# A change to a kernel

A Trainium2 kernel in Tile for eight cores. Each change is traced through the code before it is run; then its result is given, and at the end why.

## The inputs

From the reference program:

~~~python
kernel_name = 'mk_recurrent_d1_jaxref_r4_f56dfe'
_drawn_inputs = setup_float32
def setup_float32(seed: int=0):
    np.random.seed(seed)
    _w = jnp.asarray
    def _L0_attn_setup():
        import jax, jax.numpy as jnp
        import numpy as np
        HEADS = 16
        key = jax.random.key(0)
        ks = jax.random.split(key, 5)
        B, T, D = (2, 512, 512)
        s = 0.02
        return {'x': jax.random.normal(ks[0], (B, T, D), dtype=jnp.float32), 'Wq': jax.random.normal(ks[1], (D, D), dtype=jnp.float32) * s, 'Wk': jax.random.normal(ks[2], (D, D), dtype=jnp.float32) * s, 'Wv': jax.random.normal(ks[3], (D, D), dtype=jnp.float32) * s, 'Wo': jax.random.normal(ks[4], (D, D), dtype=jnp.float32) * s}
    _L0_attn_in = _L0_attn_setup()
    def _L0_ffn_setup():
        import jax, jax.numpy as jnp
        import numpy as np
        LN_EPS = 1e-05
        Q_EPS = 1e-05
        def ternary_quantize(w):
            scale = jnp.mean(jnp.abs(w))
            return jnp.clip(jnp.round(w / (scale + Q_EPS)), -1.0, 1.0)
        def layernorm(x, gamma, beta):
            mu = jnp.mean(x, axis=-1, keepdims=True)
            var = jnp.mean(jnp.square(x - mu), axis=-1, keepdims=True)
            return (x - mu) * jax.lax.rsqrt(var + LN_EPS) * gamma + beta
        key = jax.random.key(0)
        k_x, k_w = jax.random.split(key)
        B, S, D_IN, D_OUT = (4, 512, 512, 512)
        x = jax.random.normal(k_x, (B, S, D_IN), dtype=jnp.float32)
        std = np.sqrt(2.0 / D_OUT).astype(np.float32)
        weight = jax.random.normal(k_w, (D_OUT, D_IN), dtype=jnp.float32) * std
        bias = jnp.zeros((D_OUT,), dtype=jnp.float32)
        ln_gamma = jnp.ones((D_IN,), dtype=jnp.float32)
        ln_beta = jnp.zeros((D_IN,), dtype=jnp.float32)
        return {'x': x, 'weight': weight, 'bias': bias, 'ln_gamma': ln_gamma, 'ln_beta': ln_beta}
    _L0_ffn_in = _L0_ffn_setup()
    _d = {'L0_attn_x': _L0_attn_in['x'], 'L0_attn_Wq': _L0_attn_in['Wq'], 'L0_attn_Wk': _L0_attn_in['Wk'], 'L0_attn_Wv': _L0_attn_in['Wv'], 'L0_attn_Wo': _L0_attn_in['Wo'], 'L0_ffn_weight': _L0_ffn_in['weight'], 'L0_ffn_bias': _L0_ffn_in['bias'], 'L0_ffn_ln_gamma': _L0_ffn_in['ln_gamma'], 'L0_ffn_ln_beta': _L0_ffn_in['ln_beta']}
    _x0 = _d['L0_attn_x']
    _d['L0_attn_x'] = jax.random.normal(jax.random.fold_in(jax.random.key(0), 1), (2, 2048, 512), dtype=_x0.dtype)
    del _x0
    return _d
def setup_float32(seed=0):
    import zlib
    import numpy as np
    out = dict(_drawn_inputs(seed))
    spreads = {'L0_ffn_bias': (0.0, 0.8), 'L0_ffn_ln_gamma': (1.0, 0.6), 'L0_ffn_ln_beta': (0.0, 0.8)}
    factors = {'L0_attn_Wq': 8.0, 'L0_attn_Wk': 8.0}
    for name, (base, spread) in spreads.items():
        noise = np.random.default_rng([zlib.crc32(name.encode()), seed]).standard_normal(out[name].shape)
        drawn = base * np.exp(spread * noise) if base else spread * noise
        out[name] = jnp.asarray(drawn.astype(out[name].dtype))
    for name, factor in factors.items():
        out[name] = (out[name] * factor).astype(out[name].dtype)
    return out
def setup_inputs():
    return {k: jnp.asarray(v).astype(jnp.bfloat16) for k, v in setup_float32(0).items()}
~~~

## The kernel

This version passes the check below.

~~~python
from concourse import bass, mybir
ACT = mybir.ActivationFunctionType
OP = mybir.AluOpType
BF = mybir.dt.bfloat16
F32 = mybir.dt.float32
ENG = mybir.EngineType
N_CORES = 8
GROUPS = [list(range(N_CORES))]
T = 2048
D = 512
P = 128
NT = T // P
DH = 32
CW = 48
VW = 4 * CW
SCALE = 1.0 / (T ** 0.5)
EPS = 1e-5
CHUNKS = [(0, 256), (256, 512), (768, 512), (1280, 512), (1792, 256)]
OWN_TILES = [[0, 4], [1], [2], [3]]
ACT_EVAC = (0, 1)
BG = 0.42
DIRECT = (3, 4)
def input_shard_spec():
    eight = ("core_a", "core_b", "hbm")
    return {
        "L0_attn_x": ("core_a", None, None),
        "L0_attn_Wq": (None, eight),
        "L0_attn_Wk": (None, eight),
        "L0_attn_Wv": (None, eight),
    }
def kernel(tc, ins, outs):
    nc = tc.nc
    x, out = ins["L0_attn_x"], outs[0]
    pid = nc.sync.partition_id()
    grp = nc.sync.snap(pid % 4)
    with (
        tc.sbuf_pool(name="const", bufs=1) as cst,
        tc.sbuf_pool(name="data", bufs=1) as dat,
        tc.sbuf_pool(name="work", bufs=2) as wrk,
        tc.sbuf_pool(name="probs", bufs=10) as prb,
        tc.sbuf_pool(name="gpl", bufs=3) as gpl,
        tc.sbuf_pool(name="hold", bufs=3) as hld,
        tc.psum_pool(name="ps_s", bufs=2) as ps_s,
        tc.psum_pool(name="ps_a", bufs=1) as ps_a,
        tc.psum_pool(name="ps_m", bufs=2) as ps_m,
    ):
        def bank(shape, dt, name):
            return ps_m.tile(shape, dt, name=name, tag="bank")
        def evac(on_act, dst, src):
            if on_act:
                nc.scalar.copy(dst, src)
            else:
                nc.vector.tensor_copy(dst, src)
        def own_of(i):
            k = next(k for k, m in enumerate(OWN_TILES) if i in m)
            r0 = sum(CHUNKS[m][1] // 4 for m in OWN_TILES[k] if m < i)
            return k, r0, CHUNKS[i][1] // 4
        xown = [dat.tile([P, D], BF, name=f"xown{k}") for k in range(4)]
        ends = x[:, :, :].rearrange("o (q r) d -> (o q) r d", r=256)[0:8:7, bass.ds(grp * 64, 64), :]
        nc.sync.dma_start(out=xown[0][:], in_=ends)
        for i in (1, 2, 3):
            t0, w = CHUNKS[i]
            src = x[0:1, t0:t0 + w, :][:, bass.ds(grp * P, P), :].rearrange("o p d -> (o p) d")
            nc.sync.dma_start(out=xown[i][:], in_=src)
        wsb = {}
        for name in ("Wk", "Wq", "Wv"):
            w = cst.tile([P, 4, 64], BF, name=f"w_{name}")
            nc.scalar.dma_start(out=w[:], in_=ins[f"L0_attn_{name}"][:, :].rearrange("(k p) c -> p k c", p=P))
            wsb[name] = w
        fw = cst.tile([P, 4, D], BF, name="fw")
        nc.sync.dma_start(out=fw[:], in_=ins["L0_ffn_weight"][:, :].rearrange("(k p) c -> p k c", p=P))
        wo = cst.tile([P, 4, D], BF, name="wo")
        gb = cst.tile([8, P], BF, name="gb")
        brow = cst.tile([1, D], BF, name="brow")
        def late_loads():
            nc.sync.dma_start(out=gb[0:4, :], in_=ins["L0_ffn_ln_gamma"][:].rearrange("(k p) -> k p", p=P))
            nc.sync.dma_start(out=gb[4:8, :], in_=ins["L0_ffn_ln_beta"][:].rearrange("(k p) -> k p", p=P))
            nc.sync.dma_start(out=brow[:], in_=ins["L0_ffn_bias"][:].rearrange("(o d) -> o d", o=1))
            nc.sync.dma_start(out=wo[:], in_=ins["L0_attn_Wo"][:, :].rearrange("(k p) c -> p k c", p=P))
        half = cst.tile([P, 4], F32, name="half")
        nc.gpsimd.memset(half[:], -0.5)
        idn = cst.tile([P, P], BF, name="idn")
        nc.gpsimd.memset(idn[:], 1.0)
        nc.gpsimd.affine_select(out=idn[:], in_=idn[:], pattern=[[-1, P]], base=0, channel_multiplier=1,
                                compare_op=OP.is_equal, fill=0.0)
        ones = cst.tile([1, P], BF, name="ones")
        nc.vector.memset(ones[:], 1.0)
        warm = cst.tile([1, 1], F32, name="warm")
        nc.scalar.activation(warm[:], half[0:1, 0:1], ACT.Exp)
        V = cst.tile([P, NT, VW], BF, name="V")
        fil = cst.tile([P, D], BF, name="fil")
        nc.vector.memset(fil[:], 0.0)
        hm = cst.tile([P, 2], F32, name="hm")
        nc.gpsimd.memset(hm[:], 0.0)
        for h in range(2):
            for b in range(2):
                nc.gpsimd.memset(hm[64 * b + 32 * h:64 * b + 32 * h + 32, h:h + 1], 1.0)
        ones_f = cst.tile([P, P], F32, name="ones_f")
        hot = cst.tile([P, 80], BF, name="hot")
        ind = cst.tile([64, NT], BF, name="ind")
        def late_constants():
            nc.vector.memset(V[:].rearrange("p j (c e) -> p (j c) e", e=CW)[:, :, DH:CW], 1.0)
            nc.gpsimd.memset(ones_f[:], 1.0)
            nc.gpsimd.memset(hot[:], 0.0)
            nc.gpsimd.memset(hot[:, 15:48:32], 1.0)
            nc.gpsimd.memset(ind[:], 1.0)
            for m in (0, 32):
                d = ind[m:m + 32, :]
                nc.gpsimd.affine_select(out=d, in_=d, pattern=[[-1, NT]], base=-1, channel_multiplier=1,
                                        compare_op=OP.is_ge, fill=0.0)
        def spin(n):
            ps = bank([P, D], F32, "spin")
            for _ in range(n):
                nc.tensor.matmul(ps[:], lhsT=fil[:, 0:P], rhs=fil[:], start=True, stop=True)
        stt = [cst.tile([P, 6], F32, name=f"st{k}") for k in range(4)]
        mv = [cst.tile([P, 2], F32, name=f"mv{k}") for k in range(4)]
        rs = [cst.tile([P, 1], F32, name=f"rs{k}") for k in range(4)]
        xn = [dat.tile([P, D], BF, name=f"xn{k}") for k in range(4)]
        xoT = [dat.tile([P, 4, P], BF, name=f"xoT{k}") for k in range(4)]
        def stats(k):
            nc.vector.bn_stats(stt[k][:], xown[k][:])
            nc.vector.bn_aggr(mv[k][:], stt[k][:])
            nc.vector.tensor_scalar_add(rs[k][:], mv[k][:, 1:2], EPS)
            nc.gpsimd.tensor_tensor(rs[k][:], rs[k][:], half[:, 0:1], op=OP.pow)
        def norm(k):
            nc.vector.tensor_scalar(xn[k][:], xown[k][:], mv[k][:, 0:1], rs[k][:, 0:1], OP.subtract, OP.mult)
        def tr_own(k):
            tp = bank([P, 4, P], BF, "tp")
            for d in range(4):
                nc.tensor.transpose(tp[:, d, :], xn[k][:, d * P:(d + 1) * P], idn[:])
            yield 0.3
            evac(True, xoT[k][:], tp[:])
        xg = [dat.tile([P, N_CORES, 4, w // 4], BF, name=f"xg{i}") for i, (t0, w) in enumerate(CHUNKS)]
        def share(i):
            k, r0, n = own_of(i)
            with tc.collective(replica_groups=GROUPS, shared_outs=[xg[i][:]], sems=1) as cc:
                (s,) = cc.sems
                inc = cc.remote_dma_broadcast_einops(xg[i][:], xoT[k][:, :, r0:r0 + n], remote_sem=s,
                                                     repeat="R p k f -> S p R k f")
                cc.wait_inc(s, inc, acquire=[xg[i][:]])
        qT, kT = {}, {}
        def proj_kq(i, name):
            t0, w = CHUNKS[i]
            ps = bank([P, 4, w // 4], F32, "proj")
            for k in range(4):
                for b in range(2):
                    nc.tensor.matmul(ps[64 * b:64 * b + 64, :, :], lhsT=wsb[name][:, k, :],
                                     rhs=xg[i][:, 4 * b:4 * b + 4, k, :], start=k == 0, stop=k == 3,
                                     tile_position=(0, 64 * b), skip_group_check=True)
                yield w * 0.00055
            src = ps[:].rearrange("p g f -> p (g f)")
            if name == "Wk":
                kT[i] = dat.tile([P, w], BF, name=f"k{i}")
                evac(i in ACT_EVAC, kT[i][:], src)
            else:
                qT[i] = [dat.tile([P, w], BF, name=f"q{i}{h}") for h in range(2)]
                for h in range(2):
                    nc.vector.tensor_scalar(qT[i][h][:], src, hm[:, h:h + 1], None, OP.mult)
        def proj_v(i, part=0):
            t0, w = CHUNKS[i]
            n = w // 4
            per = P // n
            ps = bank([P, 2, 2, 64], F32, "vps")
            for a in range(2):
                for b in range(2):
                    for k in range(4):
                        for u in range(per):
                            g = (2 * part + a) * per + u
                            nc.tensor.matmul(ps[u * n:(u + 1) * n, a, b, :], lhsT=xg[i][:, 4 * b + g, k, :],
                                             rhs=wsb["Wv"][:, k, :], start=k == 0, stop=k == 3,
                                             tile_position=(0, u * n), skip_group_check=True)
                    yield 0.16
            j = t0 // P + 2 * part
            dst = V[:, j:j + 2, :].rearrange("p j (c e) -> p (j c) e", e=CW)[:, :, 0:DH]
            nc.vector.tensor_scalar_mul(dst, ps[:].rearrange("p a b (h e) -> p (a b h) e", e=DH), 0.5)
        def key_tile(j):
            for i, (t0, w) in enumerate(CHUNKS):
                if t0 <= j * P < t0 + w:
                    return i, (j * P - t0) // P
        mine = [dat.tile([P, 2, w], BF, name=f"mine{i}") for i, (t0, w) in enumerate(CHUNKS)]
        acc, probs, held, onorm = {}, {}, {}, {}
        def make_bins(i):
            t0, w = CHUNKS[i]
            segs = [(j, max(0, j * P - t0), w - max(0, j * P - t0)) for j in range((t0 + w) // P)]
            first = segs[:1]
            diag = [s for s in segs[1:] if s[0] * P >= t0]
            full = [s for s in segs[1:] if s[0] * P < t0]
            bins = []
            for s in first + diag + full:
                for b in bins:
                    if sum(q[2] for q in b) + s[2] <= 512:
                        b.append(s)
                        break
                else:
                    bins.append([s])
            return bins
        BINS = [make_bins(i) for i in range(len(CHUNKS))]
        def scores(i, q, h):
            t0, w = CHUNKS[i]
            b = BINS[i][q]
            sc = ps_s.tile([P, 2, 512], F32, name="sc")
            at = 0
            for (j, off, n) in b:
                kp, ka = key_tile(j)
                for c in range(2):
                    r = slice(64 * c, 64 * c + 64)
                    nc.tensor.matmul(sc[:, c, at:at + n], lhsT=kT[kp][r, ka * P:(ka + 1) * P],
                                     rhs=qT[i][h][r, off:off + n], start=True, stop=True, tile_position=(64 * c, 0))
                at += n
            pt = prb.tile([P, 2, 512], BF, name="pt")
            nc.scalar.activation(pt[:, :, 0:at], sc[:, :, 0:at], ACT.Exp, scale=SCALE)
            at = 0
            for (j, off, n) in b:
                if j * P >= t0:
                    d = pt[:, :, at:at + P]
                    nc.gpsimd.affine_select(out=d, in_=d, pattern=[[0, 2], [1, P]], base=0,
                                            channel_multiplier=-1, compare_op=OP.is_ge, fill=1.0)
                at += n
            probs[i, q, h] = pt
        def masked(dst, i, a, start):
            j = CHUNKS[i][0] // P + a
            nc.tensor.matmul(dst, lhsT=ind[:, j:j + 1].broadcast_to([64, P]), rhs=vtot[:], start=start, stop=True,
                             skip_group_check=True)
        def values(i, q, h):
            t0, w = CHUNKS[i]
            b = BINS[i][q]
            nb = w // 256
            first = q == 0 and h == 0
            last = q == len(BINS[i]) - 1 and h == 1
            if first:
                acc[i] = ps_a.tile([P, 2, 512], F32, name="acc")
            pt = probs.pop((i, q, h))
            if last and i in DIRECT:
                for a in range(w // P):
                    masked(acc[i][:, a // 2, (a % 2) * VW:(a % 2 + 1) * VW], i, a, False)
            fresh = set(range(nb)) if first else set()
            at = 0
            for z, (j, off, n) in enumerate(b):
                for bt in range(2):
                    c = 2 * bt + h
                    for a in range(off // P, w // P):
                        c0 = (a % 2) * VW + c * CW
                        s0 = at + a * P - off
                        nc.tensor.matmul(acc[i][:, a // 2, c0:c0 + CW], lhsT=pt[:, bt, s0:s0 + P],
                                         rhs=V[:, j, c * CW:(c + 1) * CW], start=a // 2 in fresh,
                                         stop=last and z == len(b) - 1, skip_group_check=True)
                        fresh.discard(a // 2)
                at += n
            if last:
                if i in DIRECT:
                    normalise(i, acc.pop(i)[:, 0:nb, 0:2 * VW])
                else:
                    hd = hld.tile([P, 2, 2 * VW], F32, name="held")
                    nc.vector.tensor_copy(hd[:, 0:nb, :], acc.pop(i)[:, 0:nb, 0:2 * VW])
                    held[i] = hd
        def add_masked(i):
            nb = CHUNKS[i][1] // 256
            h = held.pop(i)
            for z in range(nb):
                ps = bank([P, 2 * VW], F32, "mps")
                for a in range(2):
                    masked(ps[:, a * VW:(a + 1) * VW], i, 2 * z + a, True)
                yield 0.2
                nc.vector.tensor_tensor(h[:, z, :], h[:, z, :], ps[:], OP.add)
            normalise(i, h[:, 0:nb, :])
        def normalise(i, src):
            t0, w = CHUNKS[i]
            nb = w // 256
            s = src.rearrange("p z (c e) -> p z c e", e=CW)
            rec = wrk.tile([P, 2, 8], F32, name="rec")
            nc.vector.reciprocal(rec[:, 0:nb, :].unsqueeze(3), s[:, :, :, DH:DH + 1])
            o = wrk.tile([P, 4, 2, 2, 64], BF, name="o")
            for z in range(nb):
                ot = o[:, 2 * z:2 * z + 2, :, :, :].rearrange("p a b u e -> p (a b) u e")
                nc.vector.tensor_tensor(ot[:, :, 0, :].rearrange("p c (h e) -> p c h e", e=DH),
                                        s[:, z, :, 0:DH].rearrange("p (c h) e -> p c h e", h=2),
                                        rec[:, z, :].rearrange("p (c h) -> p c h", h=2).unsqueeze(3)
                                        .broadcast_to([P, 4, 2, DH]), OP.mult)
            oo = o[:, 0:w // P, :, :, :].rearrange("p a b u e -> p (a b) u e")
            nc.vector.tensor_copy(oo[:, :, 1, :], oo[:, :, 0, :])
            onorm[i] = o
        recvs = {}
        def swap(i):
            t0, w = CHUNKS[i]
            n = w // 4
            o = onorm.pop(i)
            tp = bank([P, 2, w], BF, "tp")
            for a in range(w // P):
                for b in range(2):
                    nc.tensor.transpose(tp[:, b, a * P:(a + 1) * P], o[:, a, b, :, :].rearrange("p u e -> p (u e)"), idn[:])
                yield 0.16
            nc.vector.tensor_copy(mine[i][:], tp[:])
            recv = dat.tile([P, N_CORES, n], BF, name=f"recv{i}")
            with tc.collective(replica_groups=GROUPS, shared_outs=[recv[:]], sems=1) as cc:
                (s,) = cc.sems
                send = mine[i][:].rearrange("p b (g f) -> p (b g) f", f=n)
                inc = cc.remote_dma_broadcast_einops(recv[:], send, remote_sem=s, rearrange="R p S f -> S p R f")
                cc.wait_inc(s, inc, acquire=[recv[:]])
            recvs[i] = recv
        vtot = cst.tile([64, VW], BF, name="vtot")
        def tile_sums():
            ps = bank([64, VW], F32, "vs")
            for j in range(NT):
                nc.tensor.matmul(ps[:], lhsT=hot[:, 15 - j:79 - j], rhs=V[:, j, :], start=j == 0, stop=j == NT - 1)
                if j % 4 == 3:
                    yield 0.4
            nc.vector.tensor_copy(vtot[:], ps[:])
            nc.vector.tensor_tensor(vtot[32:64, :], ps[32:64, :], vtot[32:64, :], OP.subtract)
        wqT = cst.tile([P, 4, D], BF, name="wqT")
        wgT = cst.tile([P, 4, D], BF, name="wgT")
        gbT = cst.tile([P, 8], F32, name="gbT")
        betaB = cst.tile([P, 4, P], BF, name="betaB")
        bias2 = cst.tile([P, D], F32, name="bias2")
        wqn = cst.tile([P, 4, D], BF, name="wqn")
        tot = cst.tile([P, 1], F32, name="tot")
        cc2 = cst.tile([P, 4], F32, name="cc2")
        fwf = fw[:].rearrange("p k c -> p (k c)")
        def weight_sum():
            junk = cst.tile([P, 4 * D], BF, name="junk")
            nc.scalar.activation(junk[:], fwf, ACT.Abs, accum_out=tot[:])
        def quantize():
            ps = bank([P, 1], F32, "totp")
            nc.tensor.matmul(ps[:], lhsT=ones_f[:], rhs=tot[:], start=True, stop=True)
            tg = bank([P, 8], BF, "tg")
            nc.tensor.transpose(tg[:], gb[:], idn[0:8, 0:8])
            yield 0.2
            thr = cst.tile([P, 2], F32, name="thr")
            c = 0.5 / (D * D)
            nc.vector.tensor_scalar(thr[:, 0:1], ps[:], c, 0.5 * EPS, OP.mult, OP.add)
            nc.vector.tensor_scalar(thr[:, 1:2], ps[:], -c, -0.5 * EPS, OP.mult, OP.add)
            lo = cst.tile([P, 4 * D], BF, name="lo")
            nc.vector.tensor_scalar(lo[:], fwf, thr[:, 1:2], None, OP.is_lt)
            wqf = wqn[:].rearrange("p k c -> p (k c)")
            nc.vector.tensor_scalar(wqf, fwf, thr[:, 0:1], None, OP.is_gt)
            nc.vector.tensor_tensor(wqf, wqf, lo[:], OP.subtract)
            nc.vector.tensor_copy(gbT[:], tg[:])
            nc.vector.tensor_copy(betaB[:], gbT[:, 4:8].unsqueeze(2).broadcast_to([P, 4, P]))
            den = cst.tile([P, 4], F32, name="den2")
            for k in range(4):
                nc.vector.tensor_scalar(den[:, k:k + 1], mv[k][:, 1:2], 1.0 + EPS, EPS * EPS, OP.mult, OP.add)
            nc.vector.reciprocal(den[:], den[:])
            for k in range(4):
                nc.vector.scalar_tensor_tensor(cc2[:, k:k + 1], mv[k][:, 1:2], EPS, den[:, k:k + 1],
                                               op0=OP.add, op1=OP.mult)
            root = cst.tile([P, 4], F32, name="root")
            nc.gpsimd.memset(root[:], 0.5)
            nc.gpsimd.tensor_tensor(cc2[:], cc2[:], root[:], op=OP.pow)
        def quant_tr(k0):
            tp = bank([P, 2, D], BF, "tp")
            for k in range(2):
                for a in range(4):
                    nc.tensor.transpose(tp[:, k, a * P:(a + 1) * P], wqn[:, a, (k0 + k) * P:(k0 + k + 1) * P], idn[:])
                yield 0.3
            nc.vector.tensor_copy(wqT[:, k0:k0 + 2, :], tp[:])
            for k in range(k0, k0 + 2):
                nc.vector.tensor_scalar(wgT[:, k, :], wqT[:, k, :], gbT[:, k:k + 1], None, OP.mult)
        def gate_bias():
            ps = bank([P, D], F32, "bps")
            nc.tensor.matmul(ps[:], lhsT=ones[:], rhs=brow[:], start=True, stop=False)
            for k in range(4):
                nc.tensor.matmul(ps[:], lhsT=betaB[:, k, :], rhs=wqT[:, k, :], start=False, stop=k == 3)
                yield 0.27
            nc.vector.tensor_copy(bias2[:], ps[:])
        gate = [cst.tile([P, D], F32, name=f"gate{k}") for k in range(4)]
        def make_gate(a):
            ps = bank([P, D], F32, "hps")
            for k in range(4):
                nc.tensor.matmul(ps[:], lhsT=xoT[a][:, k, :], rhs=wgT[:, k, :], start=k == 0, stop=k == 3)
                yield 0.27
            h = wrk.tile([P, D], F32, name="h")
            nc.vector.scalar_tensor_tensor(h[:], ps[:], cc2[:, a:a + 1], bias2[:], op0=OP.mult, op1=OP.add)
            th = wrk.tile([P, D], F32, name="th")
            nc.scalar.activation(th[:], h[:], ACT.Tanh, scale=0.5)
            nc.vector.scalar_tensor_tensor(gate[a][:], th[:], 1.0, h[:], op0=OP.add, op1=OP.mult)
        def deliver(i):
            t0, w = CHUNKS[i]
            own, r0, n = own_of(i)
            rows = slice(r0, r0 + n)
            recv = recvs.pop(i)
            ps = [bank([P, D], F32, "ops") for u in range(2)]
            for k in range(4):
                for u in range(2):
                    r = slice(64 * u, 64 * u + 64)
                    nc.tensor.matmul(ps[u][rows, :], lhsT=recv[r, 2 * k + u, :], rhs=wo[r, k, :], start=k == 0,
                                     stop=k == 3, tile_position=(64 * u, r0), skip_group_check=True)
                yield 0.27
            sg = wrk.tile([P, D], F32, name="sg")
            nc.vector.tensor_copy(sg[rows, :], ps[0][rows, :])
            nc.vector.tensor_tensor(sg[rows, :], ps[1][rows, :], sg[rows, :], OP.add)
            nc.vector.tensor_tensor(sg[rows, :], sg[rows, :], gate[own][rows, :], OP.mult)
            fin = wrk.tile([P, D], BF, name="fin")
            nc.vector.tensor_tensor(fin[rows, :], sg[rows, :], xown[own][rows, :], OP.add)
            got = gpl.tile([P, N_CORES, D], BF, name="got")
            with tc.collective(replica_groups=GROUPS, shared_outs=[got[rows, :, :]], sems=1) as cc:
                (s,) = cc.sems
                inc = cc.remote_dma_broadcast_einops(got[rows, :, :], fin[rows, :], remote_sem=s,
                                                     repeat="R p f -> S p R f")
                cc.wait_inc(s, inc, acquire=[got[rows, :, :]])
            for b in range(2):
                dst = out[b, t0:t0 + w, :].rearrange("(g i) d -> i g d", g=4)
                nc.sync.dma_start(out=dst, in_=got[rows, 4 * b:4 * b + 4, :])
        order = [(i, q) for i in range(len(CHUNKS)) for q in range(len(BINS[i]))]
        u0 = [2 * order.index((i, 0)) for i in range(len(CHUNKS))]
        tasks, done, state = [], set(), {"now": 0, "budget": 0.0, "cur": None}
        def task(name, at, f, *a):
            tasks.append((name, at, f, a))
        def call(f):
            f()
            return iter(())
        def step():
            if state["cur"] is None:
                for t in tasks:
                    if t[1] <= state["now"]:
                        tasks.remove(t)
                        state["cur"] = (t[0], t[2](*t[3]))
                        break
                else:
                    return False
            name, gen = state["cur"]
            try:
                state["budget"] -= next(gen)
            except StopIteration:
                done.add(name)
                state["cur"] = None
            return True
        def background():
            state["budget"] = min(state["budget"] + BG, BG)
            while state["budget"] > 0 and step():
                pass
        def finished(*names):
            for n in names:
                while n not in done:
                    if state["cur"] is None:
                        t = next(t for t in tasks if t[0] == n)
                        tasks.remove(t)
                        state["cur"] = (t[0], t[2](*t[3]))
                    step()
        def run(*gens):
            for g in gens:
                for _ in g:
                    pass
        task("v1", 2, proj_v, 1, 0)
        task("v1b", 2, proj_v, 1, 1)
        task("g1", 2, make_gate, 1)
        task("k2", 2, proj_kq, 2, "Wk")
        task("q2", 2, proj_kq, 2, "Wq")
        task("v2", 2, proj_v, 2, 0)
        task("v2b", 2, proj_v, 2, 1)
        task("g2", u0[2], make_gate, 2)
        task("g3", u0[2], make_gate, 3)
        task("k3", u0[2] + 2, proj_kq, 3, "Wk")
        task("q3", u0[2] + 2, proj_kq, 3, "Wq")
        task("v3", u0[2] + 2, proj_v, 3, 0)
        task("v3b", u0[2] + 2, proj_v, 3, 1)
        task("v4", u0[2] + 2, proj_v, 4)
        task("sums", u0[2] + 15, tile_sums)
        task("m0", u0[3], add_masked, 0)
        task("m1", u0[3], add_masked, 1)
        task("m2", u0[3] + 2, add_masked, 2)
        task("s0", u0[3] + 2, swap, 0)
        task("s1", u0[3] + 3, swap, 1)
        task("s2", u0[3] + 4, swap, 2)
        task("k4", u0[3] + 4, proj_kq, 4, "Wk")
        task("q4", u0[3] + 4, proj_kq, 4, "Wq")
        task("d0", u0[3] + 12, deliver, 0)
        task("d1", u0[3] + 14, deliver, 1)
        task("d2", u0[3] + 19, deliver, 2)
        task("s3", u0[4] + 3, swap, 3)
        task("d3", u0[4] + 8, deliver, 3)
        with tc.manual_schedule(engines={ENG.PE, ENG.DVE, ENG.Activation}):
            spin(10)
            stats(0)
            stats(1)
            norm(0)
            run(tr_own(0))
            share(0)
            norm(1)
            run(tr_own(1))
            share(1)
            stats(2)
            stats(3)
            weight_sum()
            spin(3)
            late_constants()
            run(proj_kq(0, "Wk"), proj_kq(0, "Wq"))
            late_loads()
            norm(2)
            norm(3)
            for z, (i, q) in enumerate(order):
                for h in range(2):
                    state["now"] = 2 * z + h
                    if q == 0 and h == 0 and i > 1:
                        finished(f"k{i}", f"q{i}")
                    scores(i, q, h)
                    background()
                    if z == 0 and h == 1:
                        run(proj_v(0), tr_own(2))
                        share(2)
                        run(tr_own(3))
                        share(3)
                        share(4)
                        run(quantize(), quant_tr(0), quant_tr(2))
                        run(proj_kq(1, "Wk"), proj_kq(1, "Wq"), gate_bias(), make_gate(0))
                    if z:
                        pi, pq = order[z - 1]
                        if pi and any(j * P >= CHUNKS[pi][0] for j, _, _ in BINS[pi][pq]):
                            finished(*(n for n in (f"v{pi}", f"v{pi}b") if (n, pi) != ("v4b", 4)))
                        if pi in DIRECT and pq == len(BINS[pi]) - 1:
                            finished("sums")
                        values(pi, pq, h)
            for h in range(2):
                values(*order[-1], h)
            finished(*(t[0] for t in list(tasks)))
            run(swap(4), deliver(4))
~~~

## The check

Each version is built for the chip and then run in the instruction-level simulator with its race detector on. The run must end, and the outputs must be finite and agree with the reference within bounds. A version can fail by a data race, a semaphore race, a deadlock, NaN or inf, wrong values, a read of memory that it has not written, or a refusal by the build. The simulator fills memory that was never written with NaN and refuses most reads of bytes that still belong to an earlier tile. Tile gives a tile its slot at its first write; tiles of one tag take their slots in the order in which the code first writes them, while other ready work may be reordered; a deadlock over slots is found when the kernel is built. The race detector takes semaphore waits and drains, with what follows from them, as order. Queue order serves between TensorE's matmuls and transposes, except in the row-tile case below; on another engine it does not order a compute instruction's write after an earlier compute instruction's read, whatever the distance. It also counts as data races, when nothing orders them, two engines on one PSUM bank and 32-partition quadrant, reads included; two matmuls from different row tiles of one tiling mode into one bank and quadrant; and two Pool instructions in which different Q7 cores both read or both write the same 16 partitions, the cores being counted from each operand's start partition. A wait on an engine's compute instruction covers its earlier compute instructions. Most reads of SBUF or PSUM bytes last written under another tensor's name are refused, padding included.

## Change 1, to the kernel above

~~~diff
--- before.py
+++ after.py
@@ -37,8 +37,7 @@
         tc.sbuf_pool(name="const", bufs=1) as cst,
         tc.sbuf_pool(name="data", bufs=1) as dat,
         tc.sbuf_pool(name="work", bufs=2) as wrk,
-        tc.sbuf_pool(name="probs", bufs=10) as prb,
-        tc.sbuf_pool(name="gpl", bufs=3) as gpl,
+        tc.sbuf_pool(name="probs", bufs=12) as prb,
         tc.sbuf_pool(name="hold", bufs=3) as hld,
         tc.psum_pool(name="ps_s", bufs=2) as ps_s,
         tc.psum_pool(name="ps_a", bufs=1) as ps_a,
@@ -130,14 +129,15 @@
                 nc.tensor.transpose(tp[:, d, :], xn[k][:, d * P:(d + 1) * P], idn[:])
             yield 0.3
             evac(True, xoT[k][:], tp[:])
+        def send(dst, src, **pattern):
+            cc, sems = link
+            sem = sems.pop(0)
+            inc = cc.remote_dma_broadcast_einops(dst, src, remote_sem=sem, **pattern)
+            cc.wait_inc(sem, inc, acquire=[dst])
         xg = [dat.tile([P, N_CORES, 4, w // 4], BF, name=f"xg{i}") for i, (t0, w) in enumerate(CHUNKS)]
         def share(i):
             k, r0, n = own_of(i)
-            with tc.collective(replica_groups=GROUPS, shared_outs=[xg[i][:]], sems=1) as cc:
-                (s,) = cc.sems
-                inc = cc.remote_dma_broadcast_einops(xg[i][:], xoT[k][:, :, r0:r0 + n], remote_sem=s,
-                                                     repeat="R p k f -> S p R k f")
-                cc.wait_inc(s, inc, acquire=[xg[i][:]])
+            send(xg[i][:], xoT[k][:, :, r0:r0 + n], repeat="R p k f -> S p R k f")
         qT, kT = {}, {}
         def proj_kq(i, name):
             t0, w = CHUNKS[i]
@@ -155,7 +155,10 @@
             else:
                 qT[i] = [dat.tile([P, w], BF, name=f"q{i}{h}") for h in range(2)]
                 for h in range(2):
-                    nc.vector.tensor_scalar(qT[i][h][:], src, hm[:, h:h + 1], None, OP.mult)
+                    if h == 0 and i in ACT_EVAC:
+                        nc.scalar.activation(qT[i][h][:], src, ACT.Copy, scale=hm[:, h:h + 1])
+                    else:
+                        nc.vector.tensor_scalar(qT[i][h][:], src, hm[:, h:h + 1], None, OP.mult)
         def proj_v(i, part=0):
             t0, w = CHUNKS[i]
             n = w // 4
@@ -279,7 +282,8 @@
             oo = o[:, 0:w // P, :, :, :].rearrange("p a b u e -> p (a b) u e")
             nc.vector.tensor_copy(oo[:, :, 1, :], oo[:, :, 0, :])
             onorm[i] = o
-        recvs = {}
+        recvs = [dat.tile([P, N_CORES, w // 4], BF, name=f"recv{i}") for i, (t0, w) in enumerate(CHUNKS)]
+        gots = [dat.tile([P, N_CORES, D], BF, name=f"got{k}") for k in range(4)]
         def swap(i):
             t0, w = CHUNKS[i]
             n = w // 4
@@ -290,13 +294,7 @@
                     nc.tensor.transpose(tp[:, b, a * P:(a + 1) * P], o[:, a, b, :, :].rearrange("p u e -> p (u e)"), idn[:])
                 yield 0.16
             nc.vector.tensor_copy(mine[i][:], tp[:])
-            recv = dat.tile([P, N_CORES, n], BF, name=f"recv{i}")
-            with tc.collective(replica_groups=GROUPS, shared_outs=[recv[:]], sems=1) as cc:
-                (s,) = cc.sems
-                send = mine[i][:].rearrange("p b (g f) -> p (b g) f", f=n)
-                inc = cc.remote_dma_broadcast_einops(recv[:], send, remote_sem=s, rearrange="R p S f -> S p R f")
-                cc.wait_inc(s, inc, acquire=[recv[:]])
-            recvs[i] = recv
+            send(recvs[i][:], mine[i][:].rearrange("p b (g f) -> p (b g) f", f=n), rearrange="R p S f -> S p R f")
         vtot = cst.tile([64, VW], BF, name="vtot")
         def tile_sums():
             ps = bank([64, VW], F32, "vs")
@@ -316,14 +314,10 @@
         cc2 = cst.tile([P, 4], F32, name="cc2")
         fwf = fw[:].rearrange("p k c -> p (k c)")
         def weight_sum():
-            junk = cst.tile([P, 4 * D], BF, name="junk")
-            nc.scalar.activation(junk[:], fwf, ACT.Abs, accum_out=tot[:])
+            nc.scalar.activation(wqn[:].rearrange("p k c -> p (k c)"), fwf, ACT.Abs, accum_out=tot[:])
         def quantize():
             ps = bank([P, 1], F32, "totp")
             nc.tensor.matmul(ps[:], lhsT=ones_f[:], rhs=tot[:], start=True, stop=True)
-            tg = bank([P, 8], BF, "tg")
-            nc.tensor.transpose(tg[:], gb[:], idn[0:8, 0:8])
-            yield 0.2
             thr = cst.tile([P, 2], F32, name="thr")
             c = 0.5 / (D * D)
             nc.vector.tensor_scalar(thr[:, 0:1], ps[:], c, 0.5 * EPS, OP.mult, OP.add)
@@ -333,6 +327,10 @@
             wqf = wqn[:].rearrange("p k c -> p (k c)")
             nc.vector.tensor_scalar(wqf, fwf, thr[:, 0:1], None, OP.is_gt)
             nc.vector.tensor_tensor(wqf, wqf, lo[:], OP.subtract)
+        def gate_terms():
+            tg = bank([P, 8], BF, "tg")
+            nc.tensor.transpose(tg[:], gb[:], idn[0:8, 0:8])
+            yield 0.1
             nc.vector.tensor_copy(gbT[:], tg[:])
             nc.vector.tensor_copy(betaB[:], gbT[:, 4:8].unsqueeze(2).broadcast_to([P, 4, P]))
             den = cst.tile([P, 4], F32, name="den2")
@@ -376,7 +374,7 @@
             t0, w = CHUNKS[i]
             own, r0, n = own_of(i)
             rows = slice(r0, r0 + n)
-            recv = recvs.pop(i)
+            recv, got = recvs[i], gots[own]
             ps = [bank([P, D], F32, "ops") for u in range(2)]
             for k in range(4):
                 for u in range(2):
@@ -390,12 +388,7 @@
             nc.vector.tensor_tensor(sg[rows, :], sg[rows, :], gate[own][rows, :], OP.mult)
             fin = wrk.tile([P, D], BF, name="fin")
             nc.vector.tensor_tensor(fin[rows, :], sg[rows, :], xown[own][rows, :], OP.add)
-            got = gpl.tile([P, N_CORES, D], BF, name="got")
-            with tc.collective(replica_groups=GROUPS, shared_outs=[got[rows, :, :]], sems=1) as cc:
-                (s,) = cc.sems
-                inc = cc.remote_dma_broadcast_einops(got[rows, :, :], fin[rows, :], remote_sem=s,
-                                                     repeat="R p f -> S p R f")
-                cc.wait_inc(s, inc, acquire=[got[rows, :, :]])
+            send(got[rows, :, :], fin[rows, :], repeat="R p f -> S p R f")
             for b in range(2):
                 dst = out[b, t0:t0 + w, :].rearrange("(g i) d -> i g d", g=4)
                 nc.sync.dma_start(out=dst, in_=got[rows, 4 * b:4 * b + 4, :])
@@ -439,35 +432,57 @@
             for g in gens:
                 for _ in g:
                     pass
-        task("v1", 2, proj_v, 1, 0)
-        task("v1b", 2, proj_v, 1, 1)
-        task("g1", 2, make_gate, 1)
         task("k2", 2, proj_kq, 2, "Wk")
         task("q2", 2, proj_kq, 2, "Wq")
+        task("gt", 2, gate_terms)
         task("v2", 2, proj_v, 2, 0)
         task("v2b", 2, proj_v, 2, 1)
+        task("gb", u0[2], gate_bias)
+        task("g0", u0[2], make_gate, 0)
+        task("g1", u0[2] + 2, make_gate, 1)
+        task("k3", u0[2] + 4, proj_kq, 3, "Wk")
+        task("q3", u0[2] + 4, proj_kq, 3, "Wq")
         task("g2", u0[2], make_gate, 2)
         task("g3", u0[2], make_gate, 3)
-        task("k3", u0[2] + 2, proj_kq, 3, "Wk")
-        task("q3", u0[2] + 2, proj_kq, 3, "Wq")
         task("v3", u0[2] + 2, proj_v, 3, 0)
         task("v3b", u0[2] + 2, proj_v, 3, 1)
-        task("v4", u0[2] + 2, proj_v, 4)
-        task("sums", u0[2] + 15, tile_sums)
-        task("m0", u0[3], add_masked, 0)
-        task("m1", u0[3], add_masked, 1)
-        task("m2", u0[3] + 2, add_masked, 2)
-        task("s0", u0[3] + 2, swap, 0)
-        task("s1", u0[3] + 3, swap, 1)
-        task("s2", u0[3] + 4, swap, 2)
-        task("k4", u0[3] + 4, proj_kq, 4, "Wk")
-        task("q4", u0[3] + 4, proj_kq, 4, "Wq")
-        task("d0", u0[3] + 12, deliver, 0)
-        task("d1", u0[3] + 14, deliver, 1)
-        task("d2", u0[3] + 19, deliver, 2)
-        task("s3", u0[4] + 3, swap, 3)
-        task("d3", u0[4] + 8, deliver, 3)
-        with tc.manual_schedule(engines={ENG.PE, ENG.DVE, ENG.Activation}):
+        task("v4", u0[3], proj_v, 4)
+        task("sums", u0[3] + 1, tile_sums)
+        task("k4", u0[3] + 2, proj_kq, 4, "Wk")
+        task("m0", u0[3] + 5, add_masked, 0)
+        task("m1", u0[3] + 6, add_masked, 1)
+        task("s0", u0[3] + 8, swap, 0)
+        task("m2", u0[3] + 8, add_masked, 2)
+        task("s1", u0[3] + 9, swap, 1)
+        task("s2", u0[3] + 11, swap, 2)
+        task("q4", u0[3] + 12, proj_kq, 4, "Wq")
+        task("d0", u0[3] + 14, deliver, 0)
+        task("d1", u0[3] + 16, deliver, 1)
+        task("d2", u0[3] + 20, deliver, 2)
+        task("s3", u0[4] + 6, swap, 3)
+        task("d3", u0[4] + 10, deliver, 3)
+        queue = []
+        def drain(keep):
+            for _ in range(2):
+                if len(queue) <= keep:
+                    return
+                i, q, h = queue[0]
+                if (q, h) == (0, 0):
+                    if i and len(queue) < keep + 3 and state["now"] < 2 * len(order):
+                        return
+                if i and q == 0 and h == 0:
+                    finished(*(n for n in (f"v{i}", f"v{i}b") if any(t[0] == n for t in tasks) or
+                               state["cur"] and state["cur"][0] == n))
+                if i in DIRECT and q == len(BINS[i]) - 1:
+                    finished("sums")
+                values(*queue.pop(0))
+        link = [None, None]
+        shared = [t[:] for t in (*xg, *recvs, *gots)]
+        with (
+            tc.manual_schedule(engines={ENG.PE, ENG.DVE, ENG.Activation, ENG.Pool}),
+            tc.collective(replica_groups=GROUPS, shared_outs=shared, sems=15) as cc,
+        ):
+            link[:] = cc, list(cc.sems)
             spin(10)
             stats(0)
             stats(1)
@@ -479,36 +494,33 @@
             share(1)
             stats(2)
             stats(3)
+            norm(2)
+            run(tr_own(2))
+            share(2)
+            norm(3)
+            run(tr_own(3))
+            share(3)
+            share(4)
             weight_sum()
-            spin(3)
+            spin(2)
             late_constants()
+            quantize()
             run(proj_kq(0, "Wk"), proj_kq(0, "Wq"))
             late_loads()
-            norm(2)
-            norm(3)
             for z, (i, q) in enumerate(order):
                 for h in range(2):
                     state["now"] = 2 * z + h
                     if q == 0 and h == 0 and i > 1:
                         finished(f"k{i}", f"q{i}")
                     scores(i, q, h)
+                    queue.append((i, q, h))
                     background()
                     if z == 0 and h == 1:
-                        run(proj_v(0), tr_own(2))
-                        share(2)
-                        run(tr_own(3))
-                        share(3)
-                        share(4)
-                        run(quantize(), quant_tr(0), quant_tr(2))
-                        run(proj_kq(1, "Wk"), proj_kq(1, "Wq"), gate_bias(), make_gate(0))
-                    if z:
-                        pi, pq = order[z - 1]
-                        if pi and any(j * P >= CHUNKS[pi][0] for j, _, _ in BINS[pi][pq]):
-                            finished(*(n for n in (f"v{pi}", f"v{pi}b") if (n, pi) != ("v4b", 4)))
-                        if pi in DIRECT and pq == len(BINS[pi]) - 1:
-                            finished("sums")
-                        values(pi, pq, h)
-            for h in range(2):
-                values(*order[-1], h)
+                        run(proj_v(0), quant_tr(0), quant_tr(2), proj_kq(1, "Wk"), proj_kq(1, "Wq"),
+                            proj_v(1, 0), proj_v(1, 1))
+                    drain(4)
+            state["now"] += 1
             finished(*(t[0] for t in list(tasks)))
+            while queue:
+                drain(0)
             run(swap(4), deliver(4))
~~~

### Trace

1. The hunks, in order.
 - Pools: `probs` goes from 10 to 12 slots, and `gpl` is removed.
 - `send`: takes `link` (one collective) and pops one semaphore per call. `share` uses it.
 - `proj_kq`: for chunks 0 and 1, head 0 of q is written by ScalarE `ACT.Copy` with `scale=hm[:, h:h + 1]`.
 - `recvs` and `gots`: become preallocated `dat` tiles. `swap` and `deliver` use `send`.
 - `weight_sum`: its throwaway output goes to `wqn` instead of `junk`.
 - `quantize`: loses its `yield`, the `tg` transpose and everything from `gbT` on. These move to the new generator `gate_terms`.
 - Tasks: list rewritten, with `gt`, `gb` and `g0` added.
 - `drain`/`queue`: replaces the direct `values` calls.
 - Scope: one collective with `sems=15`; Pool joins the manual schedule.
 - Main body: shares 2 to 4 move earlier, `quantize()` runs before the first projections, and the block at `z == 0 and h == 1` is rewritten.

2. Space, in bytes per partition, small tiles rounded to 32.
 - Const: projection weights 1536, fw and wo 8192, gb 256, brow 1024, half, idn, ones and warm 576, V 6144, fil 1024, hm, ones_f, hot and ind 736, stats tiles 384, vtot 384, three 4096 weight tiles 12288, gbT 32, betaB 1024, bias2 2048, tot and cc2 64, thr, lo, den and root 4192, gates 8192. Sum 48096.
 - Data: xown, xn and xoT 12288, xg 32768, mine 8192, k 4096, q 8192, recv 8192, gots 32768. Sum 106496.
 - Work 2 × 9280 = 18560, probs 12 × 2048 = 24576, hold 3 × 3072 = 9216.
 - Total 206944 against about 208 KiB. It fits by about 5900 bytes.
 - PSUM: 2 × 2 + 2 + 2 = 8 banks, unchanged.

3. Do the semaphores run out? `share` is called 5 times, `swap` 5 and `deliver` 5, which is 15 pops from `list(cc.sems)` with `sems=15`. Each serves one transfer and one wait, so no wait can be met by another transfer's increments.

4. Does `gots[own]` get overwritten while still in use? Only own 0 serves two chunks. `own_of(0)` gives r0 = 0, n = 64 and `own_of(4)` gives r0 = 64, n = 64. Rows 0-63 and 64-127 are disjoint, and the other chunks have a tile each.

5. The `probs` slots and the queue. BINS have 1, 5, 9, 13 and 8 entries, so there are 36 pairs, 72 units, and u0 = 0, 2, 12, 30, 56.
 - First trips: the queue reaches 5 at unit 4 and pops (0,0,0). Unit 5 pops (0,0,1). The head is then (1,0,0), held while `len(queue) < keep + 3`, that is below 7.
 - At length 7 two entries are popped, leaving 5; the next unit takes 6 to 4.
 - The same happens at each chunk boundary, so at most 7 `pt` tiles are live against 12 slots.
 - End: `state["now"] += 1` gives 72, so the hold no longer applies and `drain(0)` empties the queue.
 `acc` has one slot. Chunk i's last `values` reads it out before chunk i+1's first is issued, since the queue is FIFO.

6. Task order. `v4` (30) and `sums` (31) stand before `m0` (35), so `vtot` precedes its readers. `s0` stands before `m2`, so the two `o` slots suffice: o0 is transposed before o2 is written. Work due from unit 30 up to the swaps costs roughly 5 units of budget at 0.42 per unit, so `s1` is through well before chunk 3's last `values` near unit 60. `s3` at 62 follows that. `hold` keeps chunks 0 to 2 in three slots.

7. The moved early work. `quantize()` reads `tot` from `weight_sum` and `ones_f` from `late_constants`; both calls stand before it. `wqn` receives the Abs output, then is rewritten by DVE after `thr`, which depends on that activation through `tot`. Without a `yield` it is a plain function, called plainly, which is consistent.

8. The new ScalarE form reads PSUM, writes bf16 to SBUF and takes a `[P, 1]` fp32 SBUF scale. ACTIVATE accepts a per-partition pointer scale, as the Trainium skill's "ScalarE: Activation LUTs" states. The Trainium skill does not say that Copy differs in this.

9. Writers and readers of the tiles that moved into `gate_terms`: `gbT`, `betaB`, `cc2`.
 - `betaB` is read by `gate_bias`, task `gb` at u0[2] = 12. `cc2` is read by `make_gate`, from 12 on. `gt` has time 2 and stands before both in the list.
 - `gbT` has one more reader, `quant_tr`, which no hunk changes: `nc.vector.tensor_scalar(wgT[:, k, :], wqT[:, k, :], gbT[:, k:k + 1], None, OP.mult)`.

10. When does `quant_tr` run? In the block at `z == 0 and h == 1`: `run(proj_v(0), quant_tr(0), quant_tr(2), ...)`, where `state["now"]` is 1. Could `gt` have run before? `background()` at units 0 and 1 picks a task only if `t[1] <= state["now"]`, and every task time is at least 2, so `step` returns False. No `finished` call precedes: `i > 1` fails, and `drain(4)` at unit 0 returns at once with length 1. So `nc.vector.tensor_copy(gbT[:], tg[:])` is issued only after unit 2's `background()` begins.

11. Could the scheduler put the write first? Both instructions are on VectorE, and `ENG.DVE` is in `manual_schedule`, so the read stays ahead in code order. A dependency tracker would in any case see the later copy as a write after this read. No other line writes `gbT`. The old `run(quantize(), quant_tr(0), quant_tr(2))` put that write ahead of the read; the split removed this. All four reads (k = 0 to 3) take unwritten bytes.

12. Weighing. Semaphores, slots, space and row ranges close. The read of `gbT[:, k:k+1]` in `quant_tr` at unit 1, before its only writer in `gate_terms`, is certain on every schedule. It would turn `wgT` and the gates to NaN, but the unwritten read itself comes first, whether met by the builder (a tile without a slot) or by the simulator. The forecast is a failure by a read of memory never written.

Verdict before the run: it reads memory that it has not written, or goes out of bounds (chance of passing: 3 in 100).

### Result

The version read memory that it had not written, or went out of bounds.

~~~text
concourse.bass_interp.WorkerFailure: Worker process crashed during simulation: 1 (exit code 1), 2 (exit code 1), 3 (exit code 1), 4 (exit code 1), 5 (exit code 1), 6 (exit code 1), 7 (exit code 1), 8 (exit code 1)
Worker 1 raised RuntimeError: Attempt to read data for sbuf tensor gbT_202 (id: 69) accessed memory that's uninitialized
(The other workers' errors are in this exception's `raised`, and on stderr.)
~~~

## Trying a fix

Steps 9 to 12 found this fault. The message's `gbT_202` is the `gbT` that `quant_tr` reads at unit 1, before `gate_terms` writes it. The repair computes `wgT` right after that write, which keeps the deferral; its readers start at unit 12.

~~~diff
--- before.py
+++ after.py
@@ -333,4 +333,6 @@
             yield 0.1
             nc.vector.tensor_copy(gbT[:], tg[:])
+            for k in range(4):
+                nc.vector.tensor_scalar(wgT[:, k, :], wqT[:, k, :], gbT[:, k:k + 1], None, OP.mult)
             nc.vector.tensor_copy(betaB[:], gbT[:, 4:8].unsqueeze(2).broadcast_to([P, 4, P]))
             den = cst.tile([P, 4], F32, name="den2")
@@ -351,6 +353,4 @@
                 yield 0.3
             nc.vector.tensor_copy(wqT[:, k0:k0 + 2, :], tp[:])
-            for k in range(k0, k0 + 2):
-                nc.vector.tensor_scalar(wgT[:, k, :], wqT[:, k, :], gbT[:, k:k + 1], None, OP.mult)
         def gate_bias():
             ps = bank([P, D], F32, "bps")
~~~

Both `quant_tr` calls fill `wqT` at unit 1. Task `gt` is due at 2 and stands before `gb`, `g0` and the other gates, so `gbT`, then `wgT`, are written before `make_gate` reads them. No tile or bank is added. The risk left is a fault that the crash hid: the single collective with 15 semaphores, Pool in manual order, or the queue of `values` in the later chunks. By count these close, so a pass is more likely than not. Chance of passing: 77 in 100.

The patched version passed the check.

The run confirms that no unwritten read of `gbT` is left and that the single collective, Pool's manual order and the queue, which the forecast named as the risk left, pass the check; the patched version was not run on a chip. The patch cures the fault and gives up no part of the change: `wgT` is now scaled within `gate_terms`. Running `gate_terms()` ahead of `quant_tr(0)` would also order the lines, but would pull that task back into the early block.

## Why change 1 failed

The rule that decides is the check's: memory must be written before it is read. The order comes from the code, where `ENG.DVE` in `manual_schedule` keeps both instructions in line. Before the change the write stood inside `quantize()`, run just before `quant_tr(0)`.

By the code a chip would be harmed too: `wgT` would be scaled by leftover SBUF bytes instead of gamma, giving wrong gates (not run).

The trace in hindsight. The forecast was right. Steps 9 and 10 decided it: the remaining reader in `quant_tr`, and no task eligible at unit 1. The recount agrees on bins 1, 5, 9, 13 and 8, starts 0, 2, 12, 30 and 56, at most 7 live `pt` tiles, and 15 semaphores. Step 12 left open whether builder or simulator would object; it was the simulator. Step 8 left open whether `ACT.Copy` takes a pointer scale like other functions; the patched version keeps that line and passes, which settles it for the check but not for the chip.

To carry over. When part of a function run inline is split off into a scheduled task, list every reader of the tiles it writes, including readers that the diff leaves unchanged, and see that the task has issued its write before each reader is issued. If nothing else writes the tile, a reader issued before the earliest time the task can start takes unwritten bytes for certain; one issued later still needs something, such as the task order or a `finished` call, to put the write first.
